# A change to a kernel

A Trainium2 kernel in Tile. Each change is traced through the code before it is run; then its result is given, and at the end why.

## The inputs

The reference program's inputs, by name, type and shape:

~~~text
L0_attn_x: float32 [8, 1024, 512]
L0_attn_W1: float32 [512, 3072]
L0_attn_b1: float32 [3072]
L0_attn_W2: float32 [1024, 512]
L0_attn_b2: float32 [512]
L0_attn_init_h: float32 [1024]
L0_ffn_gate_w: float32 [512, 32]
L0_ffn_shared_gate_w: float32 [512, 1024]
L0_ffn_shared_up_w: float32 [512, 1024]
L0_ffn_shared_down_w: float32 [1024, 512]
L0_ffn_routed_gate_w: float32 [32, 512, 1024]
L0_ffn_routed_up_w: float32 [32, 512, 1024]
L0_ffn_routed_down_w: float32 [32, 1024, 512]
~~~

## The kernel

This version passes the check below. Parts that the changes do not touch are left out, as marked.

~~~python
from contextlib import ExitStack
import concourse.bass as bass
import concourse.tile as tile
from concourse import mybir
from concourse.masks import make_identity
from concourse._compat import with_exitstack
FP = mybir.dt.float32
I32 = mybir.dt.int32
AF = mybir.ActivationFunctionType
ALU = mybir.AluOpType
AX = mybir.AxisListType
ET = mybir.EngineType
DRAM = bass.MemoryType.DRAM
PSUM = bass.MemoryType.PSUM
# ... lines 15 to 20 stand in the diff
    376, 352, 336, 320, 320, 312, 304, 296, 296, 296, 288, 280, 280, 280, 272, 272,
    272, 264, 264, 264, 256, 256, 248, 248, 248, 240, 240, 240, 232, 232, 224, 224,
)
EPS = 1e-5
@with_exitstack
def tile_kernel(
    ctx: ExitStack,
    tc: tile.TileContext,
    x: bass.AP,
    W1: bass.AP,
    b1: bass.AP,
    W2: bass.AP,
    b2: bass.AP,
    init_h: bass.AP,
    gate_w: bass.AP,
    sgate_w: bass.AP,
    sup_w: bass.AP,
    sdown_w: bass.AP,
    rgate_w: bass.AP,
    rup_w: bass.AP,
    rdown_w: bass.AP,
    out: bass.AP,
):
    nc = tc.nc
    B, S, H = x.shape
    N = B * S
    DI = init_h.shape[0]
    E, _, I = rgate_w.shape
    KH = H // P
    NJ = DI // P
    NI = I // P
    NTILE = N // P
    NCHUNK = N // T
    CPS = S // T
    assert len(WIDTHS) == E and max(WIDTHS) <= C and list(WIDTHS) == sorted(WIDTHS, reverse=True)
    KOV = -(-(N - WIDTHS[-1]) // C)
# ... lines 57 to 67 stand in the diff
    pools = {}
    ident = const.tile([P, P], FP, name="ident")
    make_identity(nc, ident)
    ones = const.tile([P, P], FP, name="ones")
    nc.vector.memset(ones, 1.0)
    upper = const.tile([P, P], FP, name="upper")
    nc.gpsimd.affine_select(
        out=upper, in_=ones, pattern=[[1, P]], compare_op=ALU.is_gt, fill=0.0,
        base=0, channel_multiplier=-1,
    )
    later = []
    def iota(name, n, step, base, cm=0):
        tf = const.tile([P, n], FP, name=name)
        def fill():
            ti = const.tile([P, n], I32, name=name + "_i", tag="iota_i")
            nc.gpsimd.iota(ti, pattern=[[step, n]], base=base, channel_multiplier=cm)
            nc.vector.tensor_copy(tf, ti)
        later.append(fill)
        return tf
    NIO = max(NCOL, P)
    desc = iota("desc", E, -1, E)
    iot = iota("iot", NIO, 1, 0)
    thr = iota("thr", KOV, C, 0)
    descp = iota("descp", 1, 0, E, -1)
    wid = const.tile([P, E], FP, name="wid")
    def widths(first, last):
        for e in range(first, last):
            nc.vector.memset(wid[:, e : e + 1], float(WIDTHS[e]))
    tok = iota("tok", NTILE, P, 0, cm=1)
    mhalf = const.tile([P, NT], FP, name="mhalf")
# ... lines 98 to 107 stand in the diff
    def expert(where):
        e = nc.values_load(
            where, engines=[ET.SP], min_val=0, max_val=E - 1,
            skip_runtime_bounds_check_because="the numbers of experts, or a count of them, clamped",
# ... lines 112 to 162 stand in the diff
            xsT, alloc, name, W = self.xsT, self.alloc, self.name, self.width
            accs = [pools["acc"].tile([P, H], FP, tag="acc", name=f"{name}_acc{m}") for m in range(KH)]
            def down(j, h):
                for m in range(KH):
                    nc.tensor.matmul(
                        accs[m][:, :W], lhsT=wd[:, j, m * P : (m + 1) * P], rhs=h[:, :W],
                        start=(j == 0), stop=(j == NI - 1),
                    )
            last = None
            for j in range(NI):
                g = work(f"{name}_g{j}")
                u = work(f"{name}_u{j}")
                for o, w in ((g, wg), (u, wu)):
                    for k in range(KH):
                        nc.tensor.matmul(
                            o[:, :W], lhsT=w[:, k, j * P : (j + 1) * P], rhs=xsT[:, k, :W],
                            start=(k == 0), stop=(k == KH - 1),
                        )
                sig = alloc([P, C], "sig", f"{name}_sig{j}")
                nc.scalar.activation(sig[:, :W], g[:, :W], AF.Sigmoid)
                h = alloc([P, C], "h", f"{name}_h{j}")
                nc.vector.tensor_tensor(sig[:, :W], sig[:, :W], g[:, :W], ALU.mult)
                nc.vector.tensor_tensor(h[:, :W], sig[:, :W], u[:, :W], ALU.mult)
                if last is not None:
                    down(*last)
                last = (j, h)
                for step in between.get(j, ()):
                    step()
            down(*last)
            self.yT = alloc([P, KH, C], "yT", f"{name}_yT")
            for m in range(KH):
                nc.scalar.copy(self.yT[:, m, :W], accs[m][:, :W])
# ... lines 195 to 201 stand in the diff
            for m in range(KH):
                nc.tensor.transpose(
                    ps[:n, m * P : (m + 1) * P], self.yT[:, m, t * P : t * P + n], ident
                )
            z = alloc([P, H], "z", f"{name}_z{t}")
            nc.vector.tensor_tensor(z[:n, :], ps[:n, :], r[:n, 2 * H :], ALU.add)
            s = alloc([P, H], "s", f"{name}_s{t}")
            nc.scalar.activation(s[:n, :], z[:n, :], AF.Sigmoid)
            nc.vector.tensor_tensor(z[:n, :], z[:n, :], s[:n, :], ALU.mult)
            nc.vector.tensor_tensor(z[:n, :], z[:n, :], r[:n, H : 2 * H], ALU.mult)
            nc.vector.tensor_tensor(z[:n, :], z[:n, :], r[:n, :H], ALU.add)
            nc.gpsimd.indirect_dma_start(
                out=of[:, :], out_offset=bass.IndirectOffsetOnAxis(ap=col[:n, :], axis=0),
                in_=z[:n, :], in_offset=None, bounds_check=N - 1, oob_is_err=False,
            )
    NW = 7
    turn = iter(range(3 * E))
    def alloc_w(shape, name):
        i = next(turn) % NW
        return pools["wa" if i < 4 else "wb"].tile(shape, FP, tag=f"w{i}", name=name)
    def alloc2(shape, tag, name):
        bufs = {"xs": 2 * CT, "xsT": 2, "sig": 2, "h": 3, "z": 3, "s": 2, "yT": 2, "rest": CT + 1}
        pool = pools["in" if tag in ("xs", "xsT") else "by"]
# ... lines 225 to 231 stand in the diff
    ]
    NP = DI // (2 * P)
    JOBS = [
        (int(pair), kind)
        for word in "0fih 1fih 0gu 2fih 1gu 3fih 2gu 3gu".split()
        for pair, kinds in [(word[0], word[1:])] for kind in kinds
    ]
    JC = len(JOBS)
    SC = 7 * JC
    NJOB = NCHUNK * JC
    HT = T // 2
    KQ = KH // 2
    cols = {
        "f": (W1, DI), "i": (W1, 2 * DI), "h": (W1, 0), "g": (sgate_w, 0), "u": (sup_w, 0),
    }
    sdram = [dram.tile([P, 4 * KQ * P], FP, name=f"sdram{q}") for q in range(JC)]
    c1 = ExitStack()
    hp = c1.enter_context(tc.tile_pool(name="hp", bufs=1))
    xp = c1.enter_context(tc.tile_pool(name="xp", bufs=5))
    op = c1.enter_context(tc.tile_pool(name="op", bufs=1))
    sm = c1.enter_context(tc.tile_pool(name="sm", bufs=2))
    one = c1.enter_context(tc.tile_pool(name="one", bufs=1))
    ps_u = c1.enter_context(tc.tile_pool(name="ps_u", bufs=1, space=PSUM))
    pools["work"] = c1.enter_context(tc.tile_pool(name="ps_p", bufs=1, space=PSUM))
    order = ExitStack()
    order.enter_context(tc.manual_schedule())
    cj = ExitStack()
    jp = cj.enter_context(tc.tile_pool(name="jp", bufs=2, side="right"))
    ps_b = cj.enter_context(tc.tile_pool(name="ps_b", bufs=3, space=PSUM, side="right"))
    ps_x = cj.enter_context(tc.tile_pool(name="ps_x", bufs=1, space=PSUM, side="right"))
    now = 0
    steps = {}
    def at(slot, what, *args):
        assert slot >= now
        steps.setdefault(slot, []).append(lambda: what(*args))
    xnTs = {}
    class Prep:
        def __init__(self, c):
            self.c = c
            self.xs = {}
        def load(self, t):
            i = self.c * NT + t
            x_t = xp.tile([P, H], FP, tag="x", name=f"x{i}")
            nc.sync.dma_start(out=x_t, in_=xf[i * P : (i + 1) * P, :])
            self.xs[t] = x_t
        def stats(self, t):
            i = self.c * NT + t
            if t == 0:
                self.mv = sm.tile([P, NT, 2], FP, tag="mv", name=f"mv{self.c}")
                self.rs = sm.tile([P, NT], FP, tag="rs", name=f"rs{self.c}")
            st = sm.tile([P, 6], FP, tag="st", name=f"st{i}")
            nc.vector.bn_stats(st, self.xs[t])
            nc.vector.bn_aggr(self.mv[:, t, :], st)
        def variance(self, t, n):
            nc.vector.tensor_scalar(
                self.rs[:, t : t + n], self.mv[:, t : t + n, 1], EPS, None, ALU.add
            )
        def spread(self, t, n):
            rs = self.rs[:, t : t + n]
            nc.gpsimd.tensor_tensor(rs, rs, mhalf[:, :n], ALU.pow)
        def keep(self):
            rows = slice(self.c * T, (self.c + 1) * T)
            nc.sync.dma_start(out=rec2[rows, :H], in_=xf[rows, :])
        def normal(self, t):
            nc.vector.tensor_scalar(
# ... lines 297 to 312 stand in the diff
                tp.rearrange("p (k q) -> p k q", k=KH),
            )
        def router(self):
            lgp = work(f"lgp{self.c}")
            for k in range(KH):
                nc.tensor.matmul(
                    lgp[:E, :], lhsT=gw[:, k, :], rhs=xnTs[self.c][:, k, :],
                    start=(k == 0), stop=(k == KH - 1),
                )
            self.lgT = xp.tile([E, T], FP, tag="x", name=f"lgT{self.c}")
            nc.scalar.copy(self.lgT, lgp[:E, :])
        def logits(self):
            self.ps = work(f"lgt{self.c}")
            for t in range(NT):
                nc.tensor.transpose(
                    self.ps[:, t * E : (t + 1) * E], self.lgT[:, t * P : (t + 1) * P],
                    ident[:E, :E],
                )
        def choose(self):
            c = self.c
            lg = self.ps[:, : NT * E].rearrange("p (t e) -> p t e", t=NT)
            self.top = top = sm.tile([P, NT], FP, tag="top", name=f"top{c}")
            nc.vector.tensor_reduce(top, lg, AX.X, ALU.max)
            oh = sm.tile([P, NT, E], FP, tag="oh", name=f"oh{c}")
            nc.vector.tensor_tensor(
                oh, lg, top.unsqueeze(2).to_broadcast([P, NT, E]), ALU.is_equal
            )
            nc.vector.tensor_tensor(
                oh, oh, desc.unsqueeze(1).to_broadcast([P, NT, E]), ALU.mult
# ... lines 342 to 369 stand in the diff
    vrow = const.tile([4 * NJ, P], FP, name="vrow")
    nc.sync.dma_start(out=vrow[0 : 3 * NJ, :], in_=b1.rearrange("(c p) -> c p", p=P))
    nc.sync.dma_start(out=vrow[3 * NJ :, :], in_=init_h.rearrange("(c p) -> c p", p=P))
    natural = {}
    def load(n):
        p, kind = JOBS[n % JC]
        src, base = cols[kind]
# ... lines 377 to 392 stand in the diff
    at(4, later[0])
    for k, fill in enumerate(later[1:]):
        at(36 + 4 * k, fill)
    for k in range(4):
        at(60 + 3 * k, widths, k * E // 4, (k + 1) * E // 4)
    def blocks(n):
        w = natural[n]
        return [w[:, k : k + KQ, m : m + P] for m in (0, P) for k in (0, KQ)]
    sums = {}
    def sum_tile(n):
        sums[n] = jp.tile([P, 4, KQ, P], FP, tag="sums", name=f"sums{n}", bufs=3)
    def combine(n, q):
# ... lines 405 to 408 left out
        if q == 0:
            nc.gpsimd.tensor_tensor(s[:, 0], A21, A22, ALU.add)
# ... lines 411 to 435 left out
    def t_sum(c, q):
        b = xnTs[c]
# ... lines 438 to 440 left out
        o = jp.tile([P, KQ, HT], FP, tag=f"t{q}", name=f"t{q}_{c}", bufs=1)
# ... lines 442 to 451 left out
    def out_of(n):
        c, q = divmod(n, JC)
        p, kind = JOBS[q]
        outs[n] = jp.tile([P, 2, T], FP, tag="out", name=f"{kind}{c}_{p}", bufs=7)
        return outs[n]
    def bias(n, block):
        p, kind = JOBS[n % JC]
        col = "hfi".index(kind) * NJ + 2 * p + block
        return vec[:, col : col + 1]
    def plain(n, s):
        kind = JOBS[n % JC][1]
        for m in (s, s + 1) if s == 6 else (s,):
            block, k = divmod(m, KH)
            if k == 0:
                banks[n, block] = ps_b.tile([P, 512], FP, tag="b", name=f"b{block}_{n}")
            ps = banks[n, block]
            nc.tensor.matmul(
                ps, lhsT=natural[n][:, k, block * P : (block + 1) * P], rhs=xnTs[0][:, k, :],
                start=(k == 0), stop=(k == KH - 1),
            )
            if k == KH - 1:
# ... lines 473 to 477 left out
    def multiply(name, n):
# ... lines 479 to 481 left out
        S = sums.get(n)
        b = xnTs[c]
# ... lines 484 to 501 left out
        ps = banks[n, bank][:, :HT]
# ... lines 503 to 508 left out
        def part(tag, bufs):
            o = jp.tile([P, HT], FP, tag=tag, name=f"{tag}{n}", bufs=bufs)
# ... lines 511 to 522 left out
        def join(eng, out, *tags):
            l, r = (outs.pop((n, tag)) for tag in tags)
            at(now + 1, lambda: eng.tensor_tensor(out, l, r, ALU.add))
# ... lines 526 to 538 left out
        elif name == "P4":
            evict(o[:, 1, :HT], 1)
            natural.pop(n)
    ORDER = (("P1", 0), ("P4", 2), ("P5", 0), ("P7", 1), ("P2", 0), ("P6", 0), ("P3", 0))
    rnn_h, ffn_h = {}, {}
    class Cell:
        def __init__(self, c, p):
            self.c, self.p = c, p
        def tmp(self, tag):
            return jp.tile([P, 2, T], FP, tag=tag, name=f"{tag}{self.c}_{self.p}", bufs=1)
# ... lines 549 to 559 left out
        def weigh(self, v):
            v = getattr(self, v)
            nc.gpsimd.tensor_tensor(v, self.m, v, ALU.add)
        def total(self):
            self.d = self.tmp("d")
            nc.vector.tensor_tensor(self.d, self.i, self.f, ALU.add)
        def invert(self, s):
            nc.vector.reciprocal(self.d[:, s, :], self.d[:, s, :])
        def divide(self, v):
            v = getattr(self, v)
            nc.vector.tensor_tensor(v, v, self.d, ALU.mult)
        def sigmoid(self):
            self.e = self.tmp("m")
            nc.scalar.activation(self.e, self.h, AF.Sigmoid)
        def positive(self):
            nc.scalar.activation(self.h, self.h, AF.Relu)
        def value(self):
            nc.vector.scalar_tensor_tensor(self.h, self.e, 0.5, self.h, ALU.min, ALU.add)
        def weighed(self):
            nc.vector.tensor_tensor(self.f, self.f, self.h, ALU.mult)
        def scan(self, s):
            c, p = self.c, self.p
            j = 2 * p + s
            if s == 0:
                rnn_h[c, p] = hp.tile([P, 2, T], FP, tag="r", name=f"h{c}_{p}", bufs=5)
            h = rnn_h[c, p]
            start = ginit if c % CPS == 0 else carry
            nc.vector.tensor_tensor_scan(
                h[:, s, :], self.i[:, s, :], self.f[:, s, :], start[:, j : j + 1],
                ALU.mult, ALU.add,
            )
            if (c + 1) % CPS:
                nc.vector.tensor_copy(carry[:, j : j + 1], h[:, s, T - 1 : T])
# ... lines 593 to 604 left out
    class Hidden:
        def __init__(self, c, p):
            self.c, self.p = c, p
            self.n = JC * c + JOBS.index((p, "g"))
        def sigmoid(self):
            self.sig = jp.tile([P, 2, T], FP, tag="m", name=f"ssig{self.c}_{self.p}", bufs=1)
            nc.scalar.activation(self.sig, outs[self.n], AF.Sigmoid)
        def silu(self):
            nc.vector.tensor_tensor(self.sig, self.sig, outs[self.n], ALU.mult)
        def up(self):
            h = hp.tile([P, 2, T], FP, tag="s", name=f"sh{self.c}_{self.p}", bufs=6)
            nc.vector.tensor_tensor(h, self.sig, outs[self.n + 1], ALU.mult)
# ... lines 617 to 628 left out
    HC = H // 2
    UNIT = ("P1", "P2", "P6", "P5", "P7", "P3", "P4")
    tdram = {}
    def out_block(half, k, m):
        w = (W2, sdown_w)[half].rearrange("(q k p) f -> p q k f", k=2, p=P)
        return w[:, :, k, m * HC : (m + 1) * HC]
    def out_tile(name):
        return op.tile([P, NP, HC], FP, tag="wo", name=name, bufs=3)
    out_blks = {}
    def out_load(half, k, m):
        tag, bufs = (("r", 5), ("s", 6))[half]
        w = hp.tile([P, NP, HC], FP, tag=tag, name=f"wo{half}_{k}{m}", bufs=bufs)
        nc.sync.dma_start(out=w, in_=out_block(half, k, m))
        out_blks.setdefault(half, []).append(w)
    def out_sum(half, q):
        B11, B12, B21, B22 = out_blks[half][:4]
        l, r = {
            1: lambda: (B12, B11), 3: lambda: (B22, B12),
            2: lambda: (B22, out_blks[half][4]), 4: lambda: (B21, out_blks[half][5]),
        }[q]()
        o = out_tile(f"ot{half}_{q}")
        nc.vector.tensor_tensor(o, l, r, ALU.subtract)
        if q in (1, 2):
            out_blks[half].append(o)
        d = tdram[half, q] = dram.tile([P, NP * HC], FP, name=f"tdram{half}_{q}")
        at(now + 3, lambda: nc.sync.dma_start(out=d[:, :], in_=o.rearrange("p q f -> p (q f)")))
    for half, (a, b) in enumerate(((6, 18), (14, 40))):
        for k in range(4):
            at(a + 2 * k, out_load, half, *divmod(k, 2))
        for k, q in enumerate((1, 2, 4, 3)):
            at(b + 5 * k, out_sum, half, q)
    units = [(c, half) for c in range(NCHUNK) for half in range(2)]
    out_w, out_s = {}, {}
    out_next = iter([(u, name) for u in units for name in UNIT])
    def out_fetch():
# ... lines 664 to 666 left out
        half = u[1]
        o = out_w[u, name] = out_tile(f"w{name}_{half}")
        if name in ("P1", "P2", "P3"):
            k, m = {"P1": (0, 0), "P2": (1, 0), "P3": (1, 1)}[name]
            nc.sync.dma_start(out=o, in_=out_block(half, k, m))
        else:
            q = {"P5": 1, "P6": 2, "P7": 3, "P4": 4}[name]
            nc.sync.dma_start(out=o.rearrange("p q f -> p (q f)"), in_=tdram[half, q][:, :])
    HALF = 2 * P
    def out_part(c, half, p):
        h = (rnn_h, ffn_h)[half][c, p]
        return [h[:, k, m * HALF : (m + 1) * HALF] for m in range(2) for k in range(2)]
    def out_combine(c, half, q, p):
        if p == 0:
            out_s[q] = op.tile([P, NP, HALF], FP, tag=f"s{q}", name=f"s{q}_{c}_{half}")
        A11, A12, A21, A22 = out_part(c, half, p)
        o = out_s[q][:, p, :]
        eng, l, r, op_ = {
            1: lambda: (nc.gpsimd, A21, A22, ALU.add),
# ... lines 686 to 705 left out
    def out_store(c, half, m, o):
        i = (c * NT + 2 * m) * P
        rows = rec2[i : i + 2 * P, (half + 1) * H : (half + 2) * H]
        nc.sync.dma_start(out=rows.rearrange("(q p) f -> p q f", p=P), in_=o)
    def project_out():
        for n, u in enumerate(units):
            c, half = u
            chain, side = (
                ps_u.tile([P, 2, HC], FP, tag=f"u{(n + k) % 2}", name=f"u{k}_{n}")
                for k in range(2)
            )
            o = [op.tile([P, 2, H], FP, tag=f"o{m}", name=f"o{half}_{c}_{m}") for m in range(2)]
            part = {}
            def evict(name, ps):
                t = part[name] = op.tile([P, 2, HC], FP, tag="e" + name[0], name=f"{name}_{n}")
                nc.scalar.copy(t, ps)
            for name in UNIT:
                w = out_w.pop((u, name))
                ps = side if name in ("P2", "P5", "P3") else chain
                for q in range(2):
                    for p in range(NP):
                        if name in ("P1", "P2", "P4"):
                            lhs = out_part(c, half, p)[{"P1": 0, "P2": 1, "P4": 3}[name]]
# ... lines 729 to 736 left out
                        if q == 1 and p == NP - 1:
                            if name == "P1":
                                evict("a1", ps)
                            elif name == "P2":
                                nc.vector.tensor_tensor(o[0][:, :, :HC], ps, part["a1"], ALU.add)
# ... lines 742 to 745 left out
                            elif name == "P7":
                                nc.scalar.copy(o[1][:, :, HC:], ps)
                                nc.gpsimd.tensor_tensor(
                                    o[1][:, :, HC:], o[1][:, :, HC:], part["b5"], ALU.add
                                )
                            elif name == "P3":
                                nc.vector.tensor_tensor(o[0][:, :, HC:], ps, part["a2"], ALU.add)
                                at(now + 2, out_store, c, half, 0, o[0])
                            else:
                                nc.scalar.copy(o[1][:, :, :HC], ps)
                                at(now + 2, out_store, c, half, 1, o[1])
                            out_fetch()
                        yield
    class Dispatch:
        G = 16
        def big(self, shape, name):
            return xp.tile(shape, FP, tag="x", name=name)
        def bc(self, ap, n):
            return ap.unsqueeze(2).to_broadcast([P, ap.shape[1], n])
        def rep(self, ap, n):
            return ap.unsqueeze(1).to_broadcast([P, n, ap.shape[1]])
        run = None
        oos = []
        def ranks(self, q):
            G = self.G
            q *= G
            oh = self.big([P, G, E], f"ohd{q}")
# ... lines 773 to 775 left out
            prev = self.big([P, G, E], f"prev{q}")
# ... lines 777 to 781 left out
            for i in range(1, G):
                nc.vector.tensor_tensor(
                    prev[:, i, :], prev[:, i - 1, :], oh[:, i - 1, :], ALU.add
# ... lines 785 to 787 left out
            self.run = sm.tile([P, E], FP, name=f"run{q}", tag="run")
            nc.vector.tensor_tensor(self.run, prev[:, G - 1, :], oh[:, G - 1, :], ALU.add)
# ... lines 790 to 792 left out
            ps = work(f"bef{q}")
# ... lines 794 to 801 left out
            nc.vector.tensor_tensor(
                prev, ps.rearrange("p (t e) -> p t e", t=G), oh, ALU.mult
            )
            yield
            nc.vector.tensor_reduce(rank[:, q : q + G], prev, AX.X, ALU.add)
            yield
            if q + G == NTILE:
                self.totals = work("cps")
# ... lines 810 to 818 left out
        def places(self):
            one, ps = self.one, self.totals
            def col(name):
# ... lines 822 to 824 left out
            def total(of, name):
                c = col(name)
                nc.vector.tensor_reduce(c, of, AX.X, ALU.add)
                return c
            key, keyp, cnt = row("key"), col("keyp"), col("cnt")
            nc.vector.scalar_tensor_tensor(
                key, ps[:E, :E], float(E), desc[:E, :], ALU.mult, ALU.add
            )
            nc.vector.tensor_copy(cnt, ps[:E, E : E + 1])
            nc.vector.scalar_tensor_tensor(
                keyp, cnt, float(E), descp[:E, :], ALU.mult, ALU.add
# ... lines 836 to 842 left out
            nc.vector.tensor_tensor(gt, at_pos, wid[:E, :], ALU.mult)
            we = total(gt, "we")
            rest = col("left")
            nc.vector.tensor_tensor(rest, cnt, we, ALU.subtract)
            ov = row("ov", KOV)
            nc.vector.tensor_scalar(ov, thr[:E, :], rest[:, 0:1], None, ALU.is_lt)
            extra = total(ov, "extra")
            yield
            terms = self.big([E, 4 * E + 1], "terms")
            for q, (of, by) in enumerate(
                ((ident[:E, :E], pos), (ident[:E, :E], we), (upper[:E, :E], extra), (at_pos, descp))
            ):
                nc.vector.tensor_scalar(
                    terms[:, q * E : (q + 1) * E], of, by[:E, 0:1], None, ALU.mult
                )
            nc.vector.tensor_copy(terms[:, 4 * E :], extra)
            for _ in range(4):
                yield
            ps = work("terms")
# ... lines 862 to 867 left out
            for _ in range(3):
                yield
            rows = self.big([P, 4 * E + 1], "rows")
            nc.vector.tensor_copy(rows, ps[:, : 4 * E + 1])
            incl = col("incl")
            nc.vector.tensor_tensor(incl, ps[:E, 4 * E + 1 : 4 * E + 2], extra, ALU.add)
# ... lines 874 to 876 left out
            nc.vector.scalar_tensor_tensor(
                where, rows[:, 2 * E : 3 * E], float(E), rows[:, :E], ALU.mult, ALU.add
            )
            nc.vector.scalar_tensor_tensor(
                where, where, 512.0, rows[:, E : 2 * E], ALU.mult, ALU.add
            )
            nc.vector.tensor_scalar(
                eid, rows[:, 3 * E : 4 * E], -1.0, float(E), ALU.mult, ALU.add
            )
            nc.vector.tensor_copy(nov, rows[:, 4 * E :])
            for _ in range(4):
                yield
            ps = work("le")
            nc.tensor.matmul(ps[:, :MAXOV], lhsT=ones[:E, :], rhs=le, start=True, stop=True)
            for _ in range(3):
                yield
            nc.vector.tensor_scalar(ovexp, ps[:, :MAXOV], float(E - 1), None, ALU.min)
            yield
        def slots(self):
            one, G = self.one, self.G
            where = one.tile([P, NTILE], FP, name="wheres")
            for q in range(0, NTILE, G):
                oh = self.big([P, G, E], f"sel{q}")
# ... lines 900 to 903 left out
                nc.vector.tensor_tensor(oh, oh, self.rep(self.where, G), ALU.mult)
                yield
                nc.vector.tensor_reduce(where[:, q : q + G], oh, AX.X, ALU.add)
                yield
            def integer(name, src, *by):
                i = one.tile([P, NTILE], I32, name=name + "_i", tag="int", bufs=2)
                nc.vector.tensor_scalar(i, src, *by)
# ... lines 911 to 913 left out
            both = one.tile([P, NTILE], I32, name="both")
            nc.vector.tensor_copy(both, where)
            width = integer("width", both, 511, None, ALU.bitwise_and)
# ... lines 917 to 921 left out
            nc.vector.tensor_scalar(far, far, float(E), float(C), ALU.add, ALU.mult)
            nc.vector.tensor_tensor(far, far, width, ALU.subtract)
            nc.vector.tensor_scalar(place, place, float(C), None, ALU.mult)
            nc.vector.tensor_tensor(far, far, place, ALU.subtract)
            nc.vector.tensor_tensor(width, rank, width, ALU.is_ge)
            yield
            nc.vector.tensor_tensor(far, far, width, ALU.mult)
            nc.vector.tensor_tensor(far, far, place, ALU.add)
            nc.vector.tensor_tensor(far, far, rank, ALU.add)
            slot = one.tile([P, NTILE], I32, name="slot")
            nc.vector.tensor_copy(slot, far)
            yield
            col = integer("place", slot, 7, None, ALU.logical_shift_right)
            lo = integer("width", slot, P - 1, None, ALU.bitwise_and)
            nc.vector.scalar_tensor_tensor(col, lo, float(NCOL), col, ALU.mult, ALU.add)
            self.cell = one.tile([P, NTILE], I32, name="cell")
            nc.vector.tensor_copy(self.cell, col)
            yield
        NTAB = 8
        def clear(self):
            self.tabs = [
                dram.tile([P * NCOL, 1], FP, name=f"tab{k}") for k in range(self.NTAB)
            ]
            empty = self.big([P, NCOL], "empty")
            nc.vector.memset(empty, float(N))
            for tab in self.tabs:
                nc.sync.dma_start(out=tab.rearrange("(p c) o -> p (c o)", p=P), in_=empty)
        def enter(self, i):
            nc.gpsimd.indirect_dma_start(
                out=self.tabs[i % self.NTAB][:, :],
                out_offset=bass.IndirectOffsetOnAxis(ap=self.cell[:, i : i + 1], axis=0),
                in_=tok[:, i : i + 1], in_offset=None,
            )
        def collect(self):
            n = self.NTAB // 2
            self.two = [self.big([P, 2, NCOL], f"two{k}") for k in range(n)]
            for k, tab in enumerate(self.tabs):
                nc.sync.dma_start(
                    out=self.two[k // 2][:, k % 2, :],
                    in_=tab.rearrange("(p c) o -> p (c o)", p=P),
                )
        def merge(self, which):
            two = self.two
            if which < 2:
                nc.vector.tensor_tensor(two[which], two[which], two[which + 2], ALU.min)
# ... lines 967 to 973 stand in the diff
        first.spread(t, 1)
        if t:
            first.normal(t - 1)
            first.transpose(t - 1)
    first.normal(NT - 1)
    first.transpose(NT - 1)
    vps = work("vps")
    nc.tensor.transpose(vps[:, : 4 * NJ], vrow, ident[: 4 * NJ, : 4 * NJ])
    vec = const.tile([P, 4 * NJ], FP, name="vec")
    nc.vector.tensor_copy(vec, vps[:, : 4 * NJ])
    bias_h, bias_f, bias_i = (vec[:, g * NJ : (g + 1) * NJ] for g in range(3))
    h0 = vec[:, 3 * NJ :]
    ginit = const.tile([P, NJ], FP, name="ginit")
    ge = const.tile([P, NJ], FP, name="ge")
    nc.vector.tensor_scalar(ge, h0, 0.0, None, ALU.min)
    nc.scalar.activation(ge, ge, AF.Exp)
    nc.vector.tensor_scalar(ginit, ge, 1.0, None, ALU.add)
# ... lines 991 to 1003 stand in the diff
    def spread_out(gen):
        if next(gen, gen) is not gen:
            at(now + 1, spread_out, gen)
    at(SC + 90, d.clear)
    for q in range(NCHUNK // GC - 1):
        at(SC * (GC * (q + 1) - 2) + 80, lambda q=q: spread_out(d.ranks(q)))
    last = SC * (NCHUNK - 1)
    def table():
        for part in (d.ranks(NCHUNK // GC - 1), d.places(), d.slots()):
            yield from part
        first = max(now + 3, last - 2)
        end = first + (12 * NTILE) // 5
        for i in range(NTILE):
# ... lines 1017 to 1024 stand in the diff
    END = SC * NCHUNK + 18
    RATE = 7 / 3
    filled = 0
    def due(slot):
        c, s = divmod(slot, SC)
        if c == 0:
            return 0
        s -= 1
        if c == NCHUNK:
            return int(2 * (c - 1) * PER + min(max(RATE * s, 0), 2 * PER))
# ... lines 1035 to 1037 left out
        at(SC - 12 + 2 * k, out_fetch)
    for now in range(END):
        name, back = ORDER[now % 7]
        n = now // 7 - back
        if now < SC:
            plain(now // 7, now % 7)
        elif JC <= n < NJOB:
            multiply(name, n)
        for step in steps.pop(now, ()):
            step()
        while filled < due(now):
# ... lines 1049 to 1054 stand in the diff
    )
    pools["in"] = c2.enter_context(
        tc.tile_pool(name="in2", bufs=2, side="right", reuse_waits="tile")
    )
    ps_w = ctx.enter_context(
        tc.tile_pool(name="ps_w", bufs=4, space=PSUM, side="right", reuse_waits="tile")
    )
    chunks[0].weight("g")
    k = 0
    while filled < 2 * NCHUNK * PER:
        now += 1
        for step in steps.pop(now, ()):
            step()
        while filled < due(now):
            next(fill)
            filled += 1
        k += 1
        if k in (6, 26):
            chunks[0].weight("ud"[k // 26])
    next(fill, None)
    while steps:
        now += 1
        for step in steps.pop(now, ()):
# ... lines 1078 to 1083 stand in the diff
    pools["acc"] = ctx.enter_context(
        tc.tile_pool(name="ps_acc", bufs=4, space=PSUM, reuse_waits="tile")
    )
    with ExitStack() as c3:
        pools["wb"] = c3.enter_context(tc.tile_pool(name="wb", bufs=1, reuse_waits="tile"))
        pools["by"] = c3.enter_context(tc.tile_pool(name="by", bufs=2, reuse_waits="tile"))
        chunks[1].weights()
        for e, chunk in enumerate(chunks):
            chunk.gather_rest()
            if e == 0:
                chunks[1].gather_in()
            between = {j: [] for j in range(NI)}
            for t in range(CT):
# ... lines 1097 to 1102 stand in the diff
            chunk.compute(between)
        for t in range(CT):
            chunks[-1].finish(t)
    c2.close()
    with tc.tile_pool(name="wo", bufs=3) as wo, tc.tile_pool(name="so", bufs=3) as so:
        n = nc.values_load(
            nov[0:1, 0:1], min_val=0, max_val=MAXOV,
            skip_runtime_bounds_check_because="a sum of at most MAXOV comparisons of counts that sum to N",
# ... lines 1111 to 1127 stand in the diff
                chunk.finish(t)
_INS = [
    "L0_attn_x", "L0_attn_W1", "L0_attn_b1", "L0_attn_W2", "L0_attn_b2", "L0_attn_init_h",
    "L0_ffn_gate_w", "L0_ffn_shared_gate_w", "L0_ffn_shared_up_w", "L0_ffn_shared_down_w",
    "L0_ffn_routed_gate_w", "L0_ffn_routed_up_w", "L0_ffn_routed_down_w",
]
_OUTS = [((8, 1024, 512), "float32")]
def kernel(**inputs):
    import numpy as _np
    import concourse.bacc as _bacc
    import concourse.tile as _tile
# ... lines 1139 to 1142 left out
    for name in _INS:
        a = _np.ascontiguousarray(inputs[name])
        arrays[f"in_{name}_dram"] = a
        args.append(nc.dram_tensor(f"in_{name}_dram", a.shape, _mybir.dt.from_np(a.dtype), kind="ExternalInput").ap())
    for i, (shape, dtype) in enumerate(_OUTS):
        dt = _mybir.dt.from_np(_np.dtype(dtype))
        args.append(nc.dram_tensor(f"out_{i}_dram", shape, dt, kind="ExternalOutput").ap())
# ... lines 1150 to 1154 left out
~~~

## The check

Each version is built for the chip and then run in the instruction-level simulator with its race detector on. The run must end, and the outputs must be finite and agree with the reference within bounds. A version can fail by a data race, a semaphore race, a deadlock, NaN or inf, wrong values, a read of memory that it has not written, or a refusal by the build. The simulator fills memory that was never written with NaN and refuses most reads of bytes that still belong to an earlier tile. Tile gives a tile its slot at its first write; tiles of one tag take their slots in the order in which the code first writes them, while other ready work may be reordered; a deadlock over slots is found when the kernel is built. The race detector takes semaphore waits and drains, with what follows from them, as order. Queue order serves between TensorE's matmuls and transposes, except in the row-tile case below; on another engine it does not order a compute instruction's write after an earlier compute instruction's read, whatever the distance. It also counts as data races, when nothing orders them, two engines on one PSUM bank and 32-partition quadrant, reads included; two matmuls from different row tiles of one tiling mode into one bank and quadrant; and two Pool instructions in which different Q7 cores both read or both write the same 16 partitions, the cores being counted from each operand's start partition. A wait on an engine's compute instruction covers its earlier compute instructions. Most reads of SBUF or PSUM bytes last written under another tensor's name are refused, padding included.

## Change 1, to the kernel above

~~~diff
--- before.py
+++ after.py
@@ -15,6 +15,8 @@
 P = 128
 T = 512
 NT = T // P
+BL = 32
+NA = P // BL
 C = 384
 CT = C // P
 WIDTHS = (
@@ -57,11 +59,13 @@
     least = [sum(w + 1 for w in WIDTHS[E - m :]) for m in range(1, E + 1)]
     MAXOV = max(m + 1 + (N - n) // C for m, n in enumerate(least) if n <= N)
     NCOL = (E + MAXOV) * CT
+    HA = H // NA
+    HS = HA + 4
     xf = x.rearrange("b s h -> (b s) h")
     of = out.rearrange("b s h -> (b s) h")
     const = ctx.enter_context(tc.tile_pool(name="const", bufs=1))
     dram = ctx.enter_context(tc.tile_pool(name="dram", bufs=1, space=DRAM))
-    rec1 = dram.tile([N + 1, H], FP, name="rec1")
+    rec1 = dram.tile([N + 1, NA, HS], FP, name="rec1")
     rec2 = dram.tile([N + 1, 3 * H], FP, name="rec2")
     def work(name):
         return pools["work"].tile([P, 512], FP, tag="w", name=name)
@@ -98,10 +102,10 @@
     nc.vector.memset(mhalf, -0.5)
     gw = const.tile([P, KH, E], FP, name="gw")
     b2b = const.tile([P, H], FP, name="b2b")
+    quarter = const.tile([P, 1], FP, name="quarter")
     carry = const.tile([P, NJ], FP, name="carry")
     rank = const.tile([P, NTILE], FP, name="rank")
     emax = const.tile([P, NTILE], FP, name="emax")
-    idx = const.tile([P, NCOL], I32, name="idx")
     ovexp = const.tile([P, MAXOV], I32, name="ovexp")
     nov = const.tile([P, 1], I32, name="nov")
     eid = const.tile([P, E], I32, name="eid")
@@ -112,51 +116,62 @@
         )
         return [w[bass.ds(e, 1)].rearrange("o a b -> (o a) b") for w in (rgate_w, rup_w, rdown_w)]
     class Chunk:
-        def __init__(self, alloc, alloc_w, name, cols, width, w_src):
+        def __init__(self, alloc, alloc_w, name, cols, fours, width, w_src):
             self.alloc, self.alloc_w, self.name, self.w_src = alloc, alloc_w, name, w_src
-            self.width = width
+            self.width, self.cols, self.fours = width, cols, fours
             self.wt, self.src = [], None
             self.tiles = [
-                (t, min(P, width - t * P), cols[t]) for t in range(-(-width // P))
+                (t, min(P, width - t * P)) for t in range(-(-width // P))
             ]
         def weight(self, tag):
             q = "gud".index(tag)
             w = self.alloc_w([P, KH * I], f"{self.name}_w{tag}")
             w = w.rearrange("p (k f) -> p k f", k=(KH, KH, NI)[q])
             self.src = self.src or self.w_src()
-            nc.sync.dma_start(out=w, in_=self.src[q].rearrange("(k p) f -> p k f", p=P))
+            rows = "(k p) f -> p k f" if tag == "d" else "(p k) f -> p k f"
+            nc.sync.dma_start(out=w, in_=self.src[q].rearrange(rows, p=P))
             self.wt.append(w)
         def weights(self):
             for tag in "gud":
                 self.weight(tag)
-        def _gather(self, rec, width, tag):
-            rows = []
-            for t, n, col in self.tiles:
-                r = self.alloc([P, width], tag, f"{self.name}_{tag}_{t}")
+        def gather_in(self):
+            self.xs = []
+            for t, n in self.tiles:
+                r = self.alloc([P, NA, HS], "xs", f"{self.name}_xs{t}")
+                for b in range(-(-n // BL)):
+                    nc.gpsimd.indirect_dma_start(
+                        out=r[:, b, :], out_offset=None,
+                        in_=rec1.rearrange("n a d -> (n a) d"),
+                        in_offset=bass.IndirectOffsetOnAxis(ap=self.fours(t, b), axis=0),
+                    )
+                self.xs.append(r)
+        def gather_rest(self):
+            self.rest = []
+            for t, n in self.tiles:
+                col = self.cols(t)
+                r = self.alloc([P, 3 * H], "rest", f"{self.name}_rest{t}")
                 nc.gpsimd.indirect_dma_start(
-                    out=r[:n, :], out_offset=None, in_=rec[:, :],
+                    out=r[:n, :], out_offset=None, in_=rec2[:, :],
                     in_offset=bass.IndirectOffsetOnAxis(ap=col[:n, :], axis=0),
                 )
-                rows.append(r)
-            return rows
-        def gather_in(self):
-            self.xs = self._gather(rec1, H, "xs")
-        def gather_rest(self):
-            self.rest = self._gather(rec2, 3 * H, "rest")
+                self.rest.append(r)
+        def scale(self, t):
+            if t >= len(self.tiles):
+                return
+            x = self.xs[t]
+            for b in range(-(-self.tiles[t][1] // BL)):
+                nc.scalar.activation(
+                    x[:, b, :HA], x[:, b, :HA], AF.Copy, scale=x[:, b, HA : HA + 1]
+                )
         def transpose(self, t):
             if t >= len(self.tiles):
                 return
-            n = self.tiles[t][1]
+            nb = -(-self.tiles[t][1] // BL)
             if t == 0:
                 self.xsT = self.alloc([P, KH, C], "xsT", f"{self.name}_xsT")
-            ps = work(f"{self.name}_tp{t}")
-            for k in range(KH):
-                nc.tensor.transpose(
-                    ps[:, k * P : k * P + n], self.xs[t][:n, k * P : (k + 1) * P], ident[:n, :n]
-                )
-            nc.vector.tensor_copy(
-                self.xsT[:, :, t * P : t * P + n],
-                ps.rearrange("p (k q) -> p k q", k=KH)[:, :, :n],
+            nc.vector.transpose(
+                self.xsT[:, :, t * P : t * P + nb * BL].rearrange("p k (b c) -> p b k c", c=BL),
+                self.xs[t][:, :nb, :HA].rearrange("p b (r k) -> p b k r", k=KH),
             )
         def compute(self, between):
             wg, wu, wd = self.wt
@@ -195,7 +210,7 @@
         def finish(self, t):
             if t >= len(self.tiles):
                 return
-            _, n, col = self.tiles[t]
+            n, col = self.tiles[t][1], self.cols(t)
             name, alloc, r = self.name, self.alloc, self.rest[t]
             nc.vector.tensor_tensor(r[:n, H : 2 * H], r[:n, H : 2 * H], b2b[:n, :], ALU.add)
             ps = work(f"{name}_tb{t}")
@@ -225,7 +240,9 @@
         return pool.tile(shape, FP, tag=tag, name=name, bufs=bufs[tag])
     chunks = [
         Chunk(
-            alloc2, alloc_w, f"e{e}", [idx[:, e * CT + t : e * CT + t + 1] for t in range(CT)],
+            alloc2, alloc_w, f"e{e}",
+            lambda t, e=e: pools["idx"][:, e * CT + t : e * CT + t + 1],
+            lambda t, b, e=e: pools["fours"][:, b, e * CT + t : e * CT + t + 1],
             WIDTHS[e], lambda e=e: expert(eid[0:1, e : e + 1]),
         )
         for e in range(E)
@@ -297,16 +314,34 @@
                 self.xs[t], self.xs[t], self.mv[:, t, 0:1], self.rs[:, t : t + 1],
                 ALU.subtract, ALU.mult,
             )
+        def store(self, t):
+            i = (self.c * NT + t) * P
+            nc.sync.dma_start(
+                out=rec1[i : i + P, :, :HA], in_=self.xs[t].rearrange("p (a d) -> p a d", a=NA)
+            )
+        def quarters(self, t):
+            i = (self.c * NT + t) * P
+            x = self.xs[t] = xp.tile([P, NA, HA], FP, tag="x", name=f"xq{self.c * NT + t}")
+            rows = rec1[i : i + P, :, :HA].rearrange("(b c) a d -> a c b d", c=BL)
+            for a in range(NA):
+                nc.sync.dma_start(out=x[a * BL : (a + 1) * BL, :, :], in_=rows[a])
+        def turn(self, t):
+            if t == 0:
+                xnTs[self.c] = jp.tile([P, KH, T], FP, tag="xnT", name=f"xnT{self.c}")
+            nc.vector.transpose(
+                xnTs[self.c][:, :, t * P : (t + 1) * P].rearrange("p k (b c) -> p b k c", c=BL),
+                self.xs[t].rearrange("p b (r k) -> p b k r", k=KH),
+            )
         def transpose(self, t):
             if t == 0:
                 xnTs[self.c] = jp.tile([P, KH, T], FP, tag="xnT", name=f"xnT{self.c}")
-            if self.c or t > 1:
+            if t > 1:
                 tp = work(f"tp{self.c * NT + t}")
             else:
                 tp = ps_x.tile([P, 512], FP, tag=f"x{t}", name=f"tp{t}")
             for k in range(KH):
                 nc.tensor.transpose(
-                    tp[:, k * P : (k + 1) * P], self.xs[t][:, k * P : (k + 1) * P], ident
+                    tp[:, k * P : (k + 1) * P], self.xs[t].rearrange("p (q k) -> p k q", k=KH)[:, k, :], ident
                 )
             nc.scalar.copy(
                 xnTs[self.c][:, :, t * P : (t + 1) * P],
@@ -342,28 +377,35 @@
             )
             nc.vector.tensor_reduce(emax[:, c * NT : (c + 1) * NT], oh, AX.X, ALU.max)
         def score(self):
-            self.sc = sm.tile([P, NT], FP, tag="sc", name=f"sc{self.c}")
-            nc.scalar.activation(self.sc, self.top, AF.Sigmoid)
-        def scale(self, t):
-            i = self.c * NT + t
-            xn = self.xs.pop(t)
-            nc.vector.tensor_scalar(xn, xn, self.sc[:, t : t + 1], None, ALU.mult)
-            at(now + 2, lambda: nc.sync.dma_start(out=rec1[i * P : (i + 1) * P, :], in_=xn))
+            self.sc = sm.tile([P, NT, NA, HS - HA], FP, tag="sc", name=f"sc{self.c}")
+            nc.scalar.activation(
+                self.sc.rearrange("p t a d -> p t (a d)"),
+                self.top.unsqueeze(2).to_broadcast([P, NT, NA * (HS - HA)]), AF.Sigmoid,
+            )
+        def keep_score(self):
+            rows = rec1[self.c * T : (self.c + 1) * T, :, HA:]
+            for t in range(NT):
+                nc.sync.dma_start(
+                    out=rows[t * P : (t + 1) * P],
+                    in_=self.sc[:, t, :, :],
+                )
         def plan(self, g):
             g += 50 if self.c == 1 else 0
             for t in range(NT):
                 at(g + 2 + 2 * t, self.load, t)
                 at(g + 16 + 2 * t, self.stats, t)
-                at(g + 36 + 2 * t, self.normal, t)
-                at(g + 38 + 2 * t, self.transpose, t)
-                at(g + 70 + t, self.scale, t)
+                at(g + 34 + 2 * t, self.normal, t)
+                at(g + 36 + 2 * t, self.store, t)
+                at(g + 42 + 2 * t, self.quarters, t)
+                at(g + 50 + 2 * t, self.turn, t)
             at(g + 12, self.keep)
             at(g + 24, self.variance, 0, NT)
             at(g + 28, self.spread, 0, NT)
-            at(g + 48, self.router)
-            at(g + 56, self.logits)
-            at(g + 60, self.choose)
-            at(g + 66, self.score)
+            at(g + 60, self.router)
+            at(g + 66, self.logits)
+            at(g + 69, self.choose)
+            at(g + 73, self.score)
+            at(g + 76, self.keep_score)
     first = Prep(0)
     for t in range(NT):
         first.load(t)
@@ -377,16 +419,24 @@
         base += p * 2 * P
         w = natural[n] = jp.tile([P, KH, 2 * P], FP, tag="nat", name=f"nat{n}", bufs=4)
         nc.sync.dma_start(
-            out=w, in_=src[:, base : base + 2 * P].rearrange("(k p) f -> p k f", p=P)
+            out=w, in_=src[:, base : base + 2 * P].rearrange("(p k) f -> p k f", p=P)
         )
     for n in range(3):
         load(n)
-    nc.sync.dma_start(out=gw, in_=gate_w.rearrange("(k p) e -> p k e", p=P))
+    nc.sync.dma_start(out=gw, in_=gate_w.rearrange("(p k) e -> p k e", p=P))
     def zero_rows():
         nc.sync.dma_start(out=b2b, in_=b2.unsqueeze(0).to_broadcast([P, H]))
         zrow = op.tile([1, H], FP, tag="ea", name="zrow")
         nc.vector.memset(zrow, 0.0)
-        nc.gpsimd.dma_start(out=rec1[N : N + 1, :], in_=zrow)
+        nc.gpsimd.dma_start(
+            out=rec1[N : N + 1, :, :HA], in_=zrow.rearrange("o (a d) -> o a d", a=NA)
+        )
+        nc.gpsimd.dma_start(
+            out=rec1[N : N + 1, :, HA:],
+            in_=zrow[:, : NA * (HS - HA)].rearrange("o (a d) -> o a d", a=NA),
+        )
+        for a in range(NA):
+            nc.vector.memset(quarter[a * BL : (a + 1) * BL, :], float(a))
         for q in range(3):
             nc.gpsimd.dma_start(out=rec2[N : N + 1, q * H : (q + 1) * H], in_=zrow)
     at(30, zero_rows)
@@ -967,7 +1017,20 @@
             elif which == 2:
                 nc.vector.tensor_tensor(two[0], two[0], two[1], ALU.min)
             else:
-                nc.vector.tensor_tensor(idx, two[0][:, 0, :], two[0][:, 1, :], ALU.min)
+                nc.vector.tensor_tensor(two[0][:, 0, :], two[0][:, 0, :], two[0][:, 1, :], ALU.min)
+                self.table = dram.tile([P, NCOL], FP, name="table")
+                nc.sync.dma_start(out=self.table[:, :], in_=two[0][:, 0, :])
+        def numbers(self, half):
+            if half == 0:
+                nc.vector.tensor_copy(pools["idx"], self.two[0][:, 0, :])
+            f = self.big([P, 2, NCOL], f"number{half}")
+            rows = self.table.rearrange("(b c) q -> c b q", c=BL)[:, 2 * half : 2 * half + 2, :]
+            for a in range(NA):
+                nc.sync.dma_start(out=f[a * BL : (a + 1) * BL, :, :], in_=rows)
+            at(now + 3, lambda: nc.vector.tensor_scalar(
+                pools["fours"][:, 2 * half : 2 * half + 2, :], f, float(NA), quarter[:, 0:1],
+                ALU.mult, ALU.add,
+            ))
     for t in range(NT):
         first.stats(t)
         first.variance(t, 1)
@@ -991,13 +1054,14 @@
     nc.vector.reciprocal(ginit, ginit)
     nc.vector.tensor_tensor(ge, ge, ginit, ALU.mult)
     nc.vector.scalar_tensor_tensor(ginit, h0, 0.0, ge, ALU.max, ALU.add)
+    for t in range(NT):
+        at(2 + t, first.store, t)
     at(8, first.keep)
     at(5, first.router)
     at(8, first.logits)
     at(11, first.choose)
     at(14, first.score)
-    for t in range(NT):
-        at(15 + t, first.scale, t)
+    at(17, first.keep_score)
     d = Dispatch()
     d.one = one
     GC = d.G // NT
@@ -1017,8 +1081,10 @@
             at(first + (12 * i) // 5, d.enter, i)
         at(end + 4, d.collect)
         for which in range(4):
-            at(end + 13 + which // 2, d.merge, which)
-        at(max(end + 16, END + 1), chunks[0].gather_in)
+            at(end + 13 + which, d.merge, which)
+        for half in range(2):
+            at(max(end + 20, END + 1) + half, d.numbers, half)
+        at(max(end + 20, END + 1) + 5, chunks[0].gather_in)
     at(last - SC + 80, lambda: spread_out(table()))
     fill = project_out()
     PER = len(UNIT) * NP * 2
@@ -1049,6 +1115,9 @@
             next(fill)
             filled += 1
     cj.close()
+    ix = ctx.enter_context(tc.tile_pool(name="ix", bufs=1, side="right"))
+    pools["idx"] = ix.tile([P, NCOL], I32, name="idx")
+    pools["fours"] = ix.tile([P, NA, NCOL], I32, name="fours")
     c2 = ExitStack()
     pools["wa"] = c2.enter_context(
         tc.tile_pool(name="wa", bufs=1, side="right", reuse_waits="tile")
@@ -1078,6 +1147,7 @@
             step()
     pools["work"] = ps_w
     for t in range(CT):
+        chunks[0].scale(t)
         chunks[0].transpose(t)
     order.close()
     c1.close()
@@ -1097,6 +1167,7 @@
                 if e:
                     between[1 + t].append(lambda t=t: chunks[e - 1].finish(t))
                 if e + 1 < E:
+                    between[3 + t].append(lambda t=t: chunks[e + 1].scale(t))
                     between[4 + t].append(lambda t=t: chunks[e + 1].transpose(t))
             if e + 2 < E:
                 between[6] += [chunks[e + 2].weights, chunks[e + 2].gather_in]
@@ -1111,17 +1182,21 @@
         )
         with tc.For_i(0, n, 1) as i:
             ci = so.tile([P, CT], I32, tag="ci", name="ci")
-            nc.vector.tensor_copy(ci, idx[:, bass.ds(i * CT + E * CT, CT)])
+            nc.vector.tensor_copy(ci, pools["idx"][:, bass.ds(i * CT + E * CT, CT)])
+            cf = so.tile([P, NA, CT], I32, tag="cf", name="cf")
+            nc.vector.tensor_copy(cf, pools["fours"][:, :, bass.ds(i * CT + E * CT, CT)])
             def alloc(shape, tag, name):
                 return so.tile(shape, FP, tag=tag, name=name)
             chunk = Chunk(
-                alloc, lambda shape, name: wo.tile(shape, FP, tag="w", name=name), "ov", [ci[:, t : t + 1] for t in range(CT)], C,
+                alloc, lambda shape, name: wo.tile(shape, FP, tag="w", name=name), "ov",
+                lambda t: ci[:, t : t + 1], lambda t, b: cf[:, b, t : t + 1], C,
                 lambda: expert(ovexp[0:1, bass.ds(i, 1)]),
             )
             chunk.weights()
             chunk.gather_in()
             chunk.gather_rest()
             for t in range(CT):
+                chunk.scale(t)
                 chunk.transpose(t)
             chunk.compute({})
             for t in range(CT):
~~~

### Trace

1. The diff, hunk by hunk.
- BL=32, NA=4; HA=H//4=128, HS=132; `rec1` becomes [N+1,4,132].
- `quarter` [128,1] added in `const`; `idx` moves to the new pool `ix`, beside `fours` [128,4,NCOL] I32.
- `Chunk`: g/u weights use rows "(p k)"; `gather_in` does one 128-partition indirect gather per 32-token block; new `scale` on ScalarE; `transpose` becomes a VectorE 32×32 transpose with no PSUM.
- `Prep`: new `store`, `quarters` (tag "x", bufs=5), `turn`; chunk 0's PE `transpose` reads columns at stride 4; `score` writes [128,4,4,4]; `keep_score` is new; `plan` is retimed.
- `load` and `gw` use "(p k)"; `zero_rows` writes the new row N and `quarter`.
- `merge(3)` works in place and DMAs to `table`; `numbers` is new, with tag "x" tiles.
- Chunk 0 gets `store` at 2..5 and `keep_score` at 17; `merge`, `numbers` and `gather_in` are retimed; `scale` is added before the transposes; the overflow loop gets `cf`.

2. Layout of `xnT`. H=512, KH=4, N=8192, NCHUNK=16. `quarters` puts x[token 32b+c, feature 128a+d] at partition 32a+c, free (b,d). The in view "p b (r k) -> p b k r" has d=4r+k. The Trainium skill, "VectorE: DVE Perf Modes", states that the DVE transposes independent 32×32 blocks. So partition 32a+r, free (b,k,c) gets feature 128a+4r+k = 4p+k with p=32a+r. The rows "(p k)" give weight row 4p+k at [p,k], which matches. Chunk 0's "p (q k) -> p k q" takes features 4q+k to partition q, which also matches. The partition split "(b c) a d -> a c b d" is on the DRAM side, and each SBUF destination takes its partitions from dim 0.

3. Expert gather. `fours[32a+c,b,q] = 4*table[32b+c,q] + a`, from `rows` "(b c) q -> c b q" and `quarter`. Row 4·token+a of "(n a) d" is quarter a with its four score words. The largest index is 4·8192+3 = 32771, the last of 4·8193 = 32772 rows, and it is exact in fp32. Empty slots hold N, and `zero_rows` writes both `:HA` and `HA:` of that row. `store` and `keep_score` together cover all 132 words of the other rows.
For W=376, t=2: n=120, nb=4, columns 256..384 ≤ C. For W=296, t=2: n=40, nb=2, columns 256..320, and `compute` reads `:296`. For W=224 there are two tiles, the second with n=96 and nb=3, so columns reach 224. Gather, `scale` and `transpose` use the same ceil(n/32), so no unwritten block of `xs` is read. `scale=x[:, b, HA:HA+1]` lies outside the written `:HA` and starts at partition 0. The down weights keep "(k p)", as `h` requires.

4. Order in the expert loop. `scale(t)` is in `between[3+t]` and `transpose(t)` in `between[4+t]`, so each scale is traced before its transpose. These accesses are outside any critical section, and Tile tracks them. The removed PE transposes take only their `work` tiles with them.

5. Tag "x" in chunk 0: five slots. Loads x0..x3 take four and `lgT0` (slot 5) takes the fifth. The x tiles are last read by `store` at 2..5. Chunk 1 has g shifted by 50, so its first load comes later than all of these reads.

6. Tag "x" in a planned chunk. Loads fall at g+2,4,6,8 and are last read by `store` at g+36,38,40,42. `xq0` is written at g+42: at least x0..x2 are stored, so a slot exists. `xq1..xq3` follow at 44, 46, 48, with four live at most. `turn` reads them at 50, 52, 54, 56. `lgT` is written at g+60 and read by `logits` at 66. JC = 4·3+4·2 = 20 and SC = 140, so at one plan per SC a chunk holds "x" from g+2 to g+66. The old code held four x tiles until g+70..73 plus their stores, with `lgT` beside them. `plan` is therefore lighter on the tag after g+56, where `clear` (SC+90) and `ranks` (offset 80) take `big` tiles. The call of `plan` is not printed, so g itself is not fixed here.

7. Tag "x" at the table's end. `collect` takes `n = NTAB // 2` = 4 tiles, `two0..two3`. `merge(0)` reads two[2] last, `merge(1)` two[3], and `merge(2)` two[1]. `two0` now lives until `numbers(0)` copies it into `pools["idx"]`. `number0` and `number1` bring the count to three of five. Each is read three slots later, and both reads come before `gather_in` at +5 (writes at +3 and +4). No slot cycle arises.

8. Do `pools["idx"]` and `pools["fours"]` exist when first named? `numbers` runs at `max(end+20, END+1)`, END = 140·16+18 = 2258, so at 2259 or later. The loop `for now in range(END)` stops at 2257, and `ix` is created after `cj.close()`. The `cols` and `fours` lambdas are evaluated only in `gather_in`, `gather_rest` and `finish`, all later. The `while filled < 2 * NCHUNK * PER:` loop, which also pops `steps`, runs `numbers`, its `at(now + 3, ...)` and `gather_in`, and the closing `while steps:` loop whatever is left, before `chunks[0].scale(t)`.

9. Pool lifetimes. `ix` is entered on the right before `wa`, `in2` and `ps_w`, and on `ctx`, so it outlives `c2.close()` and serves the overflow loop. Right side order: `cj` closed, `ix` open, `c2` open, `c2` closed, `ix` closed: nested. `ix` takes bytes that `jp` held, and it lacks `reuse_waits="tile"`, unlike its neighbours. What the default waits on is not printed. Its first writes are `tensor_copy(pools["idx"], ...)` and the two `fours` halves, which cover all columns and all four b under the new names before any read.

10. Space. `ix` needs 5·NCOL·4 bytes; NCOL = 3·(32+MAXOV), with MAXOV about 21, gives about 3.2 KB. `idx` leaves `const` (about 0.6 KB). `xs` grows from 2048 to 2112 bytes, six slots, +384 bytes. `sc` grows to 256 bytes per slot. The total cannot be formed from the printed lines. PSUM use only falls: `ps_x` tags x0 and x1 remain.

11. Operand legality. `memset(quarter[a*32:(a+1)*32])` starts on quadrant boundaries. The `fours` `tensor_scalar` has an fp32 input and an fp32 pointer scalar at partition 0, and an I32 SBUF output. `score` reads a zero-stride broadcast [128,4,16] and writes fp32. All new DMAs keep one dtype, and their last dims are contiguous runs of 128, 4 or NCOL elements. The VectorE transposes have 128 partitions and an innermost dim of 32. Whether a 4-D pattern with an innermost step of 4 is accepted, the Trainium skill does not say.

12. DRAM read after write. `quarters` reads `rec1` rows that `store` wrote six slots earlier, and `numbers` reads `table` after `merge(3)`. The Trainium skill, "DMA: Bandwidth & Descriptors", states that one queue does not order such DMAs. Both are `dram.tile` tiles traced write-then-read, so Tile emits the completion wait. `keep_score` writes `HA:` of the same rows, bytes disjoint from those `quarters` reads.

13. Weighing. No certain fault was found: the layout, indices and coverage agree, and the slot counts stay within five. The open risks, in order of being met, are a build refusal of the strided 4-D `nc.vector.transpose` or of space for `ix`, then the reuse of `jp` bytes by `ix`. The riskiest new access is the gather through `self.fours(t, b)`, closed by the two row-N DMAs in `zero_rows` and by `gather_in` at +5, after both `fours` writes. The forecast is a pass.

Verdict before the run: it passes the check (chance of passing: 62 in 100).

### Result

The version passed the check. It also gave the right result on a Trainium2 chip.

## Why change 1 passed

A near version produced NaN or inf:

~~~text
NonfiniteError: rec1_60 has 384 nan elements, 2.272727272727273% of the runs that the gather moves
~~~

From that version to this one:

~~~diff
--- before.py
+++ after.py
@@ -378,12 +378,15 @@
             nc.vector.tensor_reduce(emax[:, c * NT : (c + 1) * NT], oh, AX.X, ALU.max)
         def score(self):
-            self.sc = sm.tile([P, NT], FP, tag="sc", name=f"sc{self.c}")
-            nc.scalar.activation(self.sc, self.top, AF.Sigmoid)
+            self.sc = sm.tile([P, NT, NA, HS - HA], FP, tag="sc", name=f"sc{self.c}")
+            nc.scalar.activation(
+                self.sc.rearrange("p t a d -> p t (a d)"),
+                self.top.unsqueeze(2).to_broadcast([P, NT, NA * (HS - HA)]), AF.Sigmoid,
+            )
         def keep_score(self):
-            rows = rec1[self.c * T : (self.c + 1) * T, :, HA : HA + 1]
+            rows = rec1[self.c * T : (self.c + 1) * T, :, HA:]
             for t in range(NT):
                 nc.sync.dma_start(
                     out=rows[t * P : (t + 1) * P],
-                    in_=self.sc[:, t : t + 1].unsqueeze(1).to_broadcast([P, NA, 1]),
+                    in_=self.sc[:, t, :, :],
                 )
         def plan(self, g):
~~~

The exposed place is the padding of `rec1`. Rows are HS = HA + 4 = 132 words wide. `gather_in` moves whole rows (`out=r[:, b, :]`, `in_=rec1.rearrange("n a d -> (n a) d")`), although of the words `HA:` `scale` uses only word `HA`. So every word must be written first. `store` writes `:HA` (128 words). `keep_score` writes `HA:` (4 words) from `self.sc[:, t, :, :]`, which `score` fills through `to_broadcast([P, NT, NA * (HS - HA)])`. The two DMAs in `zero_rows` fill both parts of row N.

The near version wrote only `HA : HA + 1`, leaving 3 words per row unwritten. One gather moves 128 × 132 = 16896 words, and 128 × 3 = 384 is 2.27% of that. Both figures match the message, which names `rec1_60`. All 128 gathered rows lacked their padding, so none was row N. The gather is likely the first of `chunks[0].gather_in`.

The rule comes from the check and the message, not from a skill page: never-written memory holds NaN, and the gather's moved runs were tested for it. `transpose` reads only `:HA`, so those 3 words likely never reach an output on a chip (near version not run there). The same gather lines stand in the passing version, protected by `rows = rec1[..., :, HA:]`.

The trace in hindsight. The forecast was right. Step 3 decided it: "`store` and `keep_score` together cover all 132 words", exactly what the near version broke. Step 13 named the gather as riskiest but credited row N and `fours`, not `keep_score`'s `HA:`.

Step 10 is false: "MAXOV about 21, gives about 3.2 KB". With `least` summing w + 1 over the narrowest experts, the maximum is 30 (m=28: 29 + (8192 − 7797)//384 = 30; m=29: 30 + (8192 − 8134)//384 = 30; at m=30 the sum 8487 exceeds N). So NCOL = 186, `ix` takes 3720 bytes, and the `idx` that leaves `const` is 744 bytes, not "about 0.6 KB". Step 11's list of runs, "128, 4 or NCOL elements", leaves out the gather, which moves runs of 132.

The result settles the strided 4-D `nc.vector.transpose` (simulator and chip), space for `ix`, and reuse of `jp` bytes. Step 6 rested on the unprinted `plan` call, step 9 on the unprinted default for `reuse_waits`, step 12 on Tile's DRAM tracking.

To carry over. When a DRAM record is widened with padding and an indirect gather moves whole rows, check that some write covers every word of the row, padding and the sentinel row included, not only the words later computed on.
